# A change to a kernel

A Trainium2 kernel in raw Bass. Each change is traced through the code before it is run; then its result is given, and at the end why.

## The inputs

From the reference program:

~~~python
kernel_name = 'mk_macaron_d1_jaxref_r8_c68d62'
_drawn_inputs = setup_inputs
def setup_inputs(seed: int=0):
    np.random.seed(seed)
    _w = jnp.asarray
    def _L0_attn_setup():
        import jax, jax.numpy as jnp
        import numpy as np
        SHIFTS = (-32, -16, -4, -1, 1, 4, 16, 32)
        LN_EPS = 1e-05
        key = jax.random.key(seed)
        k_x, k_g, k_v, k_gm, k_bt = jax.random.split(key, 5)
        B, L, D = (4, 512, 128)
        n = len(SHIFTS) + 1
        scale = 1.0 / np.sqrt(D)
        x = jax.random.normal(k_x, (B, L, D), dtype=jnp.float32)
        gate_W = jax.random.normal(k_g, (n * D, D), dtype=jnp.float32) * scale
        value_W = jax.random.normal(k_v, (D, D), dtype=jnp.float32) * scale
        gamma = jnp.ones((D,), dtype=jnp.float32)
        beta = jnp.zeros((D,), dtype=jnp.float32)
        return {'x': x, 'gate_W': gate_W, 'value_W': value_W, 'gamma': gamma, 'beta': beta}
    _L0_attn_in = _L0_attn_setup()
    def _L0_ffn_setup():
        import jax, jax.numpy as jnp
        import numpy as np
        HIDDEN = 128
        NUM_EXPERTS = 8
        TOP_K = 2
        key = jax.random.key(seed)
        k_x, k_r, k_w1, k_w2 = jax.random.split(key, 4)
        x = jax.random.normal(k_x, (4, 256, HIDDEN), dtype=jnp.float32)
        router_w = jax.random.normal(k_r, (NUM_EXPERTS, HIDDEN), dtype=jnp.float32) * HIDDEN ** (-0.5)
        w1 = jax.random.normal(k_w1, (NUM_EXPERTS, HIDDEN, 2 * HIDDEN), dtype=jnp.float32) * HIDDEN ** (-0.5)
        w2 = jax.random.normal(k_w2, (NUM_EXPERTS, 2 * HIDDEN, HIDDEN), dtype=jnp.float32) * (2 * HIDDEN) ** (-0.5)
        return {'x': x, 'router_w': router_w, 'w1': w1, 'w2': w2}
    _L0_ffn_in = _L0_ffn_setup()
    _d = {'L0_attn_x': _L0_attn_in['x'], 'L0_attn_gate_W': _L0_attn_in['gate_W'], 'L0_attn_value_W': _L0_attn_in['value_W'], 'L0_attn_gamma': _L0_attn_in['gamma'], 'L0_attn_beta': _L0_attn_in['beta'], 'L0_ffn_router_w': _L0_ffn_in['router_w'], 'L0_ffn_w1': _L0_ffn_in['w1'], 'L0_ffn_w2': _L0_ffn_in['w2']}
    _x0 = _d['L0_attn_x']
    _d['L0_attn_x'] = jax.random.normal(jax.random.fold_in(jax.random.key(seed), 1), (4, 1024, 128), dtype=_x0.dtype)
    del _x0
    return _d
def setup_inputs(seed=0):
    import zlib
    import numpy as np
    out = dict(_drawn_inputs(seed))
    spreads = {'L0_attn_gamma': (1.0, 0.2), 'L0_attn_beta': (0.0, 0.1)}
    factors = {}
    for name, (base, spread) in spreads.items():
        noise = np.random.default_rng([zlib.crc32(name.encode()), seed]).standard_normal(out[name].shape)
        drawn = base * np.exp(spread * noise) if base else spread * noise
        out[name] = jnp.asarray(drawn.astype(out[name].dtype))
    for name, factor in factors.items():
        out[name] = (out[name] * factor).astype(out[name].dtype)
    return out
~~~

## The kernel

This version passes the check below. Parts that the changes do not touch are left out, as marked.

~~~python
from contextlib import ExitStack
import concourse.bass as bass
from concourse import mybir
F32 = mybir.dt.float32
F32R = mybir.dt.float32r
ALU = mybir.AluOpType
ACT = mybir.ActivationFunctionType
AX_X = mybir.AxisListType.X
P = 128
SHIFTS = (0, -32, -16, -4, -1, 1, 4, 16, 32)
LN_EPS = 1e-05
BELOW_ALL = -3.0e38
def macaron_program(nc, x_in, gate_W, value_W, gamma, beta, router_w, w1, w2, out):
    BATCH, SEQ, D = x_in.shape
    E, _, FF = w1.shape
    T = BATCH * SEQ
    BLK = 512
    TPB = BLK // P
    NB = T // BLK
    BPS = SEQ // BLK
    FH = FF // P
    NS = len(SHIFTS)
    U = NS + 1
    HALO = max(SHIFTS)
    LAG = 3
    HB = 4
    TPS = SEQ // P
# ... lines 28 to 30 left out
    POOL_UNITS = (2, 5, 8)
    DVE_UNITS = tuple(u for u in range(1, U) if u not in POOL_UNITS)
    NPU, NDU = len(POOL_UNITS), len(DVE_UNITS)
    x_tiles = x_in.rearrange("b s d -> (b s) d").rearrange("(n p) d -> p n d", p=P)
    out_tiles = out.rearrange("b s d -> (b s) d").rearrange("(n p) d -> p n d", p=P)
    def zero(n):
        return isinstance(n, int) and n == 0
    with ExitStack() as ctx:
        def sb(name, shape, dt=F32):
            return ctx.enter_context(nc.sbuf_tensor(name, shape, dt))
        def psum(name, shape):
            return ctx.enter_context(nc.psum_tensor(name, shape, F32))
        def sem(name):
            return ctx.enter_context(nc.semaphore(name))
        x_res = sb("x_res", [P, NB * TPB, D])
        xT_hi = sb("xT_hi", [P, NB, BLK], F32R)
        xT_lo = sb("xT_lo", [P, NB, BLK], F32R)
        w1_hi = sb("w1_hi", [P, E, FF], F32R)
        w1_lo = sb("w1_lo", [P, E, FF], F32R)
        w2_hi = sb("w2_hi", [P, E, FH, D], F32R)
# ... lines 51 to 58 stand in the diff
        h_lo = sb("h_lo", [P, HB, FH, BLK], F32R)
# ... lines 60 to 70 stand in the diff
        rt_raw = sb("rt_raw", [E, D])
        ident = sb("ident", [P, P])
        gamma_b = sb("gamma_b", [P, D])
        beta_b = sb("beta_b", [P, D])
        stats = sb("stats", [P, 2, TPB, 6])
        mv = sb("mv", [P, 2, TPB, 2])
        veps = sb("veps", [P, 2, TPB])
        rstd = sb("rstd", [P, 2, TPB])
        stats_o = sb("stats_o", [P, TPS, 6])
# ... lines 80 to 86 left out
        rank = sb("rank", [P, TPB, E])
        top = sb("top", [P, 8, TPB])
        pick = sb("pick", [P, 6, TPB, E])
        w16 = sb("w16", [P, TPB, 2 * E])
        ps_up = psum("ps_up", [P, 2, FH, BLK])
        ps_out = psum("ps_out", [P, 2, BLK])
        ps_t = psum("ps_t", [P, TPB, P])
        ps_r = psum("ps_r", [P, BLK])
        ps_y, ps_w = ps_out[:, 0, :], ps_out[:, 1, :]
        logits = ps_r[:, :].rearrange("p (t c) -> p t c", c=P)[:, :, 0:E]
# ... lines 97 to 103 stand in the diff
        s_sel, s_rank, s_pad = sem("sel_ready"), sem("rank_ready"), sem("rows_cleared")
        s_rtT, s_rts = sem("router_turned"), sem("router_split")
        s_w1h, s_w1l, s_w2h, s_w2l = (sem(n) for n in ("w1_hi_ready", "w1_lo_ready", "w2_hi_ready", "w2_lo_ready"))
        s_mixT, s_mixh, s_mixl = sem("mixw_turned"), sem("mixw_hi_ready"), sem("mixw_lo_ready")
        class Norm:
            def __init__(self, n):
# ... lines 110 to 116 stand in the diff
        s_yT, s_yt, s_xnew = sem("yT_copied"), sem("y_turned"), sem("x_updated")
        s_mm, s_v, s_gate, s_dg, s_pg, s_dl, s_pl = (
            sem(n) for n in ("mix_product_done", "value_copied", "gate_ready", "dve_gate_used", "pool_gate_used", "dve_mix_link", "pool_mix_link"))
        s_psum_p, s_mixed, s_ot, s_ol, s_ostat, s_oveps, s_orstd, s_nb, s_z, s_zg, s_xb, s_xmix = (
# ... lines 121 to 126 stand in the diff
        @block.sync
        def _(sp):
            sp.dma_start(x_res[:, 0:TPB, :], x_tiles[:, 0:TPB, :]).then_inc(s_x0, 16)
# ... lines 130 to 133 left out
            sp.dma_start(mix_raw[:, 1:U, :], gate_W.rearrange("(u e) d -> e u d", e=P)).then_inc(s_mixw, 16)
            sp.dma_start(x_res[:, TPB:, :], x_tiles[:, TPB:, :]).then_inc(s_x1, 16)
            sp.dma_start(gamma_b[:], gamma.rearrange("(a d) -> a d", a=1).partition_broadcast(P)).then_inc(s_gb, 16)
            sp.dma_start(beta_b[:], beta.rearrange("(a d) -> a d", a=1).partition_broadcast(P)).then_inc(s_gb, 16)
            with sp.Fori(0, NB) as b:
                sp.wait_ge(s_xnew, b + NB + 1)
                sp.dma_start(out_tiles[:, bass.ds(b * TPB, TPB), :], xblk(b)).then_inc(s_out, 16)
            sp.wait_ge(s_out, 16 * NB)
        @block.tensor
        def _(pe):
            def turn_x(s, xn, n, free):
                pe.wait_ge(s.xn, n + 1)
                for sm, v in free:
                    pe.wait_ge(sm, v)
# ... lines 148 to 164 stand in the diff
                for j in range(TPB):
                    t = pe.transpose(ps_r[0:2 * E, j * P:(j + 1) * P], w16[:, j, :], ident[:])
                t.then_inc(s_wt, 1)
            def up(b, e, g, warm):
                if warm:
                    pe.wait_ge(s_gelu, g - 1)
                for k in range(FH):
                    w = slice(k * P, (k + 1) * P)
                    pe.matmul(ps_up[:, e % 2, k, :], w1_hi[:, e, w], xT_hi[:, bass.ds(b, 1), :], start=True, stop=False)
                    pe.matmul(ps_up[:, e % 2, k, :], w1_hi[:, e, w], xT_lo[:, bass.ds(b, 1), :], start=False, stop=False)
                    t = pe.matmul(ps_up[:, e % 2, k, :], w1_lo[:, e, w], xT_hi[:, bass.ds(b, 1), :], start=False, stop=True)
                t.then_inc(s_up, 1)
            def spread(e, g, n, par):
                if e == 0:
                    pe.wait_ge(s_wT, n + 1)
                if not zero(g):
                    pe.wait_ge(s_scaled, g)
                pe.matmul(ps_w, sel[:, e, :], wT[:, bass.ds(par, 1), :], start=True, stop=True).then_inc(s_bc, 1)
            def down(e, g, n):
                pe.wait_ge(s_hi, g + 1)
                pe.wait_ge(s_lo, g + 1)
# ... lines 186 to 192 left out
            def turn_y(n, free):
                pe.wait_ge(s_yT, n + 1)
                for sm, v in free:
                    pe.wait_ge(sm, v)
                for j in range(TPB):
                    t = pe.transpose(ps_t[:, j, :], yT[:, j * P:(j + 1) * P], ident[:])
                t.then_inc(s_yt, 1)
            def ffn_block(layer, b, first, last, second=False):
                n = layer * NB + b
                cold = first and layer == 0
                for e in range(E):
                    g = n * E + e
                    if first and e == 0:
                        pe.wait_ge(nf.split, 2 * n + 2)
                    if cold and e % 2 == 0:
                        pe.wait_ge(s_w1l, e // 2 + 1)
                    up(b, e, g, not (cold and e < 2))
                    if cold and e == 0:
# ... lines 211 to 218 stand in the diff
                        down(e - LAG, g - LAG, n)
                    elif not first:
                        down(e - LAG + E, g - LAG, n - 1)
                    if e == 2 and not last:
                        if cold:
# ... lines 224 to 231 stand in the diff
                    if e == 3 and not first:
                        if not last:
                            free = [(nf.split, 2 * n + 4)]
                        else:
# ... lines 236 to 242 stand in the diff
                    if e == 7 and not last:
                        turn_weights(n + 1)
            def ffn_layer(layer):
                ffn_block(layer, 0, True, False)
                if layer == 0:
                    ffn_block(layer, 1, False, False, second=True)
                with pe.Fori(2 - layer, NB - 1) as b:
                    ffn_block(layer, b, False, False)
                ffn_block(layer, NB - 1, False, True)
# ... lines 252 to 260 stand in the diff
                elif r == 1:
                    pe.wait_ge(s_mixl, 1)
                else:
                    pe.wait_ge(nf.split, 4)
                for k, u in enumerate(MIXW_ROUNDS[r]):
                    t = pe.transpose(ps_t[:, k, :], mix_raw[:, u, :], ident[:])
                t.then_inc(s_mixT, 1)
            def turn_mixed(i):
                pe.wait_ge(s_mixed, i + 1)
# ... lines 270 to 311 stand in the diff
            with pe.Fori(1, BATCH - 1) as i:
# ... lines 313 to 335 stand in the diff
                act.wait_ge(s_up, g + 1)
                if warm:
                    act.wait_ge(s_scaled, g - 1)
                act.activation(gelu_h[:, e % 2, :, :], ps_up[:, e % 2, :, :], ACT.Gelu).then_inc(s_gelu, 1)
            def h_round(e, g, warm):
                act.wait_ge(s_scaled, g + 1)
                if warm:
                    act.wait_ge(s_down, g - HB + 1)
                act.activation(h_hi[:, e % HB, :, :], scaled_h[:, e % HB, :, :], ACT.Copy).then_inc(s_hi, 1)
            def y_copy(n):
                act.wait_ge(s_down, (n + 1) * E)
                if not zero(n):
                    act.wait_ge(s_yt, n)
                act.activation(yT[:], ps_y, ACT.Copy).then_inc(s_yT, 1)
            def ffn_block(layer, b, first, last):
                n = layer * NB + b
                cold = first and layer == 0
                for e in range(E):
                    g = n * E + e
                    if e == 0 and not first:
                        weights_copy(n, b % 2)
                    if e == 3 and not last:
# ... lines 358 to 365 stand in the diff
                        mix_weights_round(MIXW_STEPS.index(e - 1))
                    gelu(e, g, not (cold and e < 2))
                    if cold and e == 0:
                        weights_copy(0, 0)
                    if e == 6 and not last:
# ... lines 371 to 376 stand in the diff
                ffn_block(layer, 0, True, False)
                with act.Fori(1, NB - 1) as b:
                    ffn_block(layer, b, False, False)
# ... lines 380 to 388 stand in the diff
                act.activation(mix_hi[:, us[0]:us[-1] + 1, :], ps_t[:, 0:len(us), :], ACT.Copy).then_inc(s_mixh, 1)
            def normalise_out(i):
                act.wait_ge(s_nb, i + 1)
                act.wait_ge(s_ot, i + 1)
# ... lines 393 to 405 stand in the diff
                        act.wait_ge(s_dg, (i - turn) * NDU + DVE_UNITS.index(prev) + 1)
                act.activation(scaled_h[:, (u - 1) % HB, :, :], ps_up[:, u % 2, :, :], ACT.Sigmoid).then_inc(s_gate, 1)
            def value_copy(i, first):
                act.wait_ge(s_mm, i * U + 1)
                v = v_pad[:, bass.ds(i % 2, 1), :].rearrange("p a c -> p (a c)")
                pv = ps_up[:, 0, :, :].rearrange("p k c -> p (k c)")
                act.activation(v[:, HALO:HALO + SEQ], pv, ACT.Copy)
                act.activation(v[:, 0:HALO], pv[:, SEQ - HALO:SEQ], ACT.Copy)
# ... lines 414 to 427 stand in the diff
            act.wait_ge(s_w1, 16)
# ... lines 429 to 443 stand in the diff
            def norm_stats(s, w, xb, n):
                for j in range(TPB):
                    t = dve.bn_stats(stats[:, w, j, :], xb(j))
                t.then_inc(s.link, 1)
                dve.wait_ge(s.link, n + 1)
                dve.memset(wait_pad[:], 0.0)
                for j in range(TPB):
                    t = dve.bn_aggr(mv[:, w, j, :], stats[:, w, j, :])
                t.then_inc(s.stat, 1)
            def norm_apply(s, w, xb, xn, n):
                dve.wait_ge(s.rstd, n + 1)
                for j in range(TPB):
                    t = dve.tensor_scalar(xn[:, j, :], xb(j), mv[:, w, j, 0:1], rstd[:, w, j:j + 1], ALU.subtract, ALU.mult)
                t.then_inc(s.xn, 1)
            def norm_split(s, b, n):
                dve.wait_ge(s.split, 2 * n + 1)
                src = ps_t[:, :, :].rearrange("p j c -> p (j c)")
                hi = xT_hi[:, bass.ds(b, 1), :].rearrange("p a c -> p (a c)")
                lo = xT_lo[:, bass.ds(b, 1), :].rearrange("p a c -> p (a c)")
                dve.tensor_tensor(lo, src, hi.bitcast(F32), ALU.subtract).then_inc(s.split, 1)
# ... lines 464 to 469 left out
            def best(n):
                v1, r1, v2, r2, gap = (top[:, k, :] for k in range(5))
                k1, s1, lg2, k2, s2 = (pick[:, k, :, :] for k in range(5))
                dve.wait_ge(s_lgt, n + 1)
                link(dve.tensor_reduce(v1, logits, AX_X, ALU.max), n, 1)
                link(dve.tensor_tensor(k1, logits, spread_e(v1), ALU.is_equal), n, 2)
                link(dve.tensor_tensor(k1, k1, rank[:], ALU.mult), n, 3)
                link(dve.tensor_reduce(r1, k1, AX_X, ALU.max), n, 4)
                link(dve.tensor_tensor(s1, k1, spread_e(r1), ALU.is_equal), n, 5)
                link(dve.scalar_tensor_tensor(lg2, s1, BELOW_ALL, logits, ALU.mult, ALU.add), n, 6)
            def second_best(n):
                v1, r1, v2, r2, gap = (top[:, k, :] for k in range(5))
                k1, s1, lg2, k2, s2 = (pick[:, k, :, :] for k in range(5))
                link(dve.tensor_reduce(v2, lg2, AX_X, ALU.max), n, 7)
                dve.tensor_tensor(gap, v1, v2, ALU.subtract).then_inc(s_gap, 1)
                link(dve.tensor_tensor(k2, lg2, spread_e(v2), ALU.is_equal), n, 8)
                link(dve.tensor_tensor(k2, k2, rank[:], ALU.mult), n, 9)
                link(dve.tensor_reduce(r2, k2, AX_X, ALU.max), n, 10)
                link(dve.tensor_tensor(s2, k2, spread_e(r2), ALU.is_equal), n, 11)
            def expert_weights(n):
                th, wa, wb = (top[:, k, :] for k in (5, 6, 7))
                s1, s2, wsum = pick[:, 1, :, :], pick[:, 4, :, :], pick[:, 5, :, :]
                dve.wait_ge(s_tanh, n + 1)
                link(dve.tensor_scalar(wa, th, 0.25, 0.25, ALU.mult, ALU.add), n, 12)
                link(dve.tensor_scalar(wb, th, -0.25, 0.25, ALU.mult, ALU.add), n, 13)
                link(dve.tensor_tensor(s1, s1, spread_e(wa), ALU.mult), n, 14)
                link(dve.tensor_tensor(s2, s2, spread_e(wb), ALU.mult), n, 15)
                link(dve.tensor_tensor(wsum, s1, s2, ALU.add), n, 16)
                link(dve.tensor_copy(w16[:, :, 0:E].bitcast(F32R), wsum), n, 17)
                dve.tensor_tensor(w16[:, :, E:2 * E], wsum, w16[:, :, 0:E], ALU.subtract).then_inc(s_w16, 1)
            def mix_weights_rest(r):
# ... lines 501 to 503 left out
                dve.tensor_tensor(mix_lo[:, w, :], ps_t[:, 0:len(us), :], mix_hi[:, w, :].bitcast(F32), ALU.subtract).then_inc(s_mixl, 1)
            def scale_h(e, g, warm):
                dve.wait_ge(s_gelu, g + 1)
                dve.wait_ge(s_bc, g + 1)
                if warm:
                    dve.wait_ge(s_lo, g - HB + 1)
                w = ps_w.unsqueeze(1).broadcast_to([P, FH, BLK])
                dve.tensor_tensor(scaled_h[:, e % HB, :, :], gelu_h[:, e % 2, :, :], w, ALU.mult).then_inc(s_scaled, 1)
            def residual(b, n):
                dve.wait_ge(s_yt, n + 1)
                dve.tensor_tensor(xblk(b), ps_t[:], xblk(b), ALU.add).then_inc(s_xnew, 1)
            def xtile(b):
                return lambda j: x_res[:, bass.ds(b * TPB + j, 1), :].rearrange("p a d -> p (a d)")
            def ffn_block(layer, b, first, last):
                n = layer * NB + b
                cold = first and layer == 0
                for e in range(E):
# ... lines 521 to 526 left out
                    if not last:
# ... lines 528 to 535 left out
                        if e == 4:
                            best(n + 1)
                    if e == 3 and not first:
                        residual(b - 1, n - 1)
                    if layer == 0 and not first:
                        if e == 3:
                            dve.wait_ge(s_xnew, n)
                            dve.memset(wait_pad[:], 0.0)
                            norm_stats(nm, 1, xtile(b - 1), b - 1)
                        if e == 5:
                            norm_apply(nm, 1, xtile(b - 1), xn_mix, b - 1)
                        if e == 7:
                            norm_split(nm, b - 1, b - 1)
                    if not last:
                        if e == 5:
                            second_best(n + 1)
                        if e == 6:
# ... lines 553 to 559 stand in the diff
                with dve.Fori(1, NB - 1) as b:
# ... lines 561 to 610 stand in the diff
                    dve.wait_ge(s_z, i)
                dve.memset(wait_pad[:], 0.0)
                for j in range(TPS):
                    t = dve.bn_aggr(mv_o[:, j, :], stats_o[:, j, :])
                t.then_inc(s_ostat, 1)
            def mix_bias(i):
                dve.wait_ge(s_orstd, i + 1)
                dve.scalar_tensor_tensor(nbias_o[:], mv_o[:, :, 0], -1.0, rstd_o[:], ALU.mult, ALU.mult).then_inc(s_nb, 1)
            def mix_residual(i):
                dve.wait_ge(s_zg, i + 1)
                dve.wait_ge(s_xb, i + 1)
                xs = x_res[:, bass.ds(i * TPS, TPS), :]
                dve.tensor_tensor(xs, xs, z_mix[:], ALU.add).then_inc(s_xmix, 1)
# ... lines 624 to 637 stand in the diff
            norm_split(nf, 0, 0)
            dve.wait_ge(s_const, 2)
            dve.tensor_copy(sel[:], sel_raw[:]).then_inc(s_sel, 1)
            dve.wait_ge(s_rank, 1)
            best(0)
            second_best(0)
            expert_weights(0)
            ffn_layer(0)
            mix_gates(0, True)
# ... lines 647 to 655 stand in the diff
        @block.gpsimd
        def _(pool):
            def norm_rstd(s, w, n):
                pool.wait_ge(s.stat, n + 1)
                pool.tensor_tensor(veps[:, w, :], mv[:, w, :, 1], eps_c[:, 0:TPB], ALU.add).then_inc(s.veps, 1)
                pool.wait_ge(s.veps, n + 1)
                pool.tensor_tensor(rstd[:, w, :], veps[:, w, :], m_half[:, 0:TPB], ALU.pow).then_inc(s.rstd, 1)
            def h_rest(e, g, warm):
                pool.wait_ge(s_hi, g + 1)
                if warm:
                    pool.wait_ge(s_down, g - HB + 1)
                pool.tensor_tensor(h_lo[:, e % HB, :, :], scaled_h[:, e % HB, :, :], h_hi[:, e % HB, :, :].bitcast(F32),
                                   ALU.subtract).then_inc(s_lo, 1)
            def ffn_block(layer, b, first, last):
                n = layer * NB + b
                cold = first and layer == 0
                for e in range(E):
                    g = n * E + e
                    if e == 0 and not last:
                        norm_rstd(nf, 0, n + 1)
# ... lines 676 to 681 stand in the diff
                    ffn_block(layer, b, False, False)
                ffn_block(layer, NB - 1, False, True)
            def mix_gates(i, first, last=False):
                v = v_pad[:, bass.ds(i % 2, 1), :].rearrange("p a c -> p (a c)")
                pool.wait_ge(s_v, i + 1)
                for m, u in enumerate(POOL_UNITS):
                    pool.wait_ge(s_gate, i * NS + u)
                    if m == 0 and not first:
                        pool.wait_ge(s_mixed, i)
                    if m > 1:
                        pool.wait_ge(s_pl, i * (NPU - 2) + m - 1)
# ... lines 693 to 709 stand in the diff
            def out_rstd(i):
                pool.wait_ge(s_ostat, i + 1)
                pool.tensor_tensor(veps_o[:], mv_o[:, :, 1], eps_c[:], ALU.add).then_inc(s_oveps, 1)
                pool.wait_ge(s_oveps, i + 1)
                pool.tensor_tensor(rstd_o[:], veps_o[:], m_half[:], ALU.pow).then_inc(s_orstd, 1)
            def times_gamma(i):
                pool.wait_ge(s_z, i + 1)
                pool.tensor_tensor(z_mix[:], z_mix[:], gamma_b[:].unsqueeze(1).broadcast_to([P, TPS, D]), ALU.mult).then_inc(s_zg, 1)
            pool.memset(ident[:], 0.0)
# ... lines 719 to 722 left out
            pool.affine_select(out=ident[:], in_=ident[:], compare_op=ALU.not_equal, fill=1.0,
                               base=0, pattern=[[-1, P]], channel_multiplier=1).then_inc(s_const, 1)
            norm_rstd(nf, 0, 0)
# ... lines 726 to 731 left out
            for c in range(0, E, 2):
                if c in (0, 2):
                    pool.wait_ge(s_w1h, 1 + c // 2)
                pool.tensor_tensor(w1_lo[:, c:c + 2, :], w1_raw[:, c:c + 2, :], w1_hi[:, c:c + 2, :].bitcast(F32),
                                   ALU.subtract).then_inc(s_w1l, 1)
            pool.wait_ge(s_w2h, 1)
            for c in range(0, E, 2):
# ... lines 739 to 754 stand in the diff
    import numpy as _np
    import concourse.bacc as _bacc
# ... lines 757 to 769 left out
~~~

## The check

Each version is built for the chip and then run in the instruction-level simulator with its race detector on. The run must end, and the outputs must be finite and agree with the reference within bounds. A version can fail by a data race, a semaphore race, a deadlock, NaN or inf, wrong values, a read of memory that it has not written, or a refusal by the build. The simulator fills memory that was never written with NaN and refuses most reads of bytes that still belong to an earlier tile.

## Change 1, to the kernel above

~~~diff
--- before.py
+++ after.py
@@ -51,8 +51,8 @@
         w2_lo = sb("w2_lo", [P, E, FH, D], F32R)
         mix_hi = sb("mix_hi", [P, U, P], F32R)
         mix_lo = sb("mix_lo", [P, U, P], F32R)
-        rt_hi = sb("rt_hi", [P, E], F32R)
-        rt_lo = sb("rt_lo", [P, E], F32R)
+        rtT = sb("rtT", [P, E])
+        xT_full = sb("xT_full", [P, BLK])
         gelu_h = sb("gelu_h", [P, 2, FH, BLK])
         scaled_h = sb("scaled_h", [P, HB, FH, BLK])
         h_hi = sb("h_hi", [P, HB, FH, BLK], F32R)
@@ -60,11 +60,11 @@
         pool_mix = sb("pool_mix", [P, 2, SEQ])
         v_pad = sb("v_pad", [P, 2, SEQ + 2 * HALO])
         mixed = sb("mixed", [P, SEQ])
+        prod_2 = sb("prod_2", [P, SEQ])
         z_mix = sb("z_mix", [P, TPS, D])
         xn_ffn = sb("xn_ffn", [P, TPB, D])
         xn_mix = sb("xn_mix", [P, TPB, D])
         yT = sb("yT", [P, BLK])
-        lgT = sb("lgT", [P, BLK])
         wT = sb("wT", [P, 2, BLK], F32R)
         sel = sb("sel", [P, E, P], F32R)
         sel_raw = sb("sel_raw", [P, E, P])
@@ -97,7 +97,8 @@
         w1_raw = scaled_h[:, 0:2, :, :].rearrange("p a k c -> p (a k c)").rearrange("p (e f) -> p e f", e=E)
         w2_raw = scaled_h[:, 2:4, :, :].rearrange("p a k c -> p (a k c)").rearrange("p (e k d) -> p e k d", e=E, k=FH)
         mix_raw = pool_mix[:, :, :].rearrange("p a c -> p (a c)")[:, 0:U * D].rearrange("p (u d) -> p u d", u=U)
-        acc_d, prod_d = gelu_h[:, 0, :, :].rearrange("p k c -> p (k c)"), gelu_h[:, 1, :, :].rearrange("p k c -> p (k c)")
+        acc_d = gelu_h[:, 0, :, :].rearrange("p k c -> p (k c)")
+        prod_d = (gelu_h[:, 1, :, :].rearrange("p k c -> p (k c)"), prod_2[:])
         acc_p, prod_p = pool_mix[:, 0, :], pool_mix[:, 1, :]
         s_x0, s_x1, s_w1, s_w2, s_rt, s_mixw, s_gb = (sem(n) for n in ("x0_in", "x1_in", "w1_in", "w2_in", "rt_in", "mixw_in", "gb_in"))
         s_zero, s_const = sem("consts_cleared"), sem("consts_ready")
@@ -110,7 +111,7 @@
                 self.link, self.stat, self.veps, self.rstd, self.xn, self.turned, self.split = (
                     sem(f"{n}_{k}") for k in ("link", "stats_ready", "veps_ready", "rstd_ready", "xn_ready", "turned", "split"))
         nf, nm = Norm("ffn"), Norm("mix")
-        s_lg, s_lgT, s_lgt = sem("logitsT_ready"), sem("logitsT_copied"), sem("logits_ready")
+        s_xf, s_lgt = sem("xT_full_ready"), sem("logits_ready")
         s_tl, s_gap, s_tanh, s_w16, s_wt, s_wT = (sem(n) for n in ("top_link", "gap_ready", "tanh_ready", "w16_ready", "wT_turned", "wT_ready"))
         s_up, s_bc, s_gelu, s_scaled, s_hi, s_lo, s_down = (
             sem(n) for n in ("up_done", "weights_spread", "gelu_done", "scaled_done", "h_hi_done", "h_lo_done", "down_done"))
@@ -121,6 +122,10 @@
             sem(n) for n in ("pool_sum_ready", "mixed_ready", "mixed_turned", "out_link", "out_stats_ready", "out_veps_ready",
                              "out_rstd_ready", "out_bias_ready", "z_ready", "z_gamma_ready", "x_beta_ready", "x_mixed"))
         s_out = sem("out_stored")
+        def turned_mix(i, j):
+            if isinstance(i, int) and i == BATCH - 1:
+                return ps_t[:, j, :] if j < TPB else ps_r[:, (j - TPB) * P:(j - TPB + 1) * P]
+            return ps_out[:, j // TPB, (j % TPB) * P:(j % TPB + 1) * P]
         def xblk(b):
             return x_res[:, bass.ds(b * TPB, TPB), :]
         block = ctx.enter_context(nc.Block())
@@ -148,17 +153,12 @@
                 for j in range(TPB):
                     t = pe.transpose(ps_t[:, j, :], xn[:, j, :], ident[:])
                 t.then_inc(s.turned, 1)
-            def router(b, n):
-                pe.wait_ge(nf.split, 2 * n + 2)
+            def router(n):
+                pe.wait_ge(s_xf, n + 1)
                 if not zero(n):
                     pe.wait_ge(s_wT, n)
-                pe.matmul(ps_r[0:E, :], rt_hi[:], xT_hi[:, bass.ds(b, 1), :], start=True, stop=False)
-                pe.matmul(ps_r[0:E, :], rt_hi[:], xT_lo[:, bass.ds(b, 1), :], start=False, stop=False)
-                pe.matmul(ps_r[0:E, :], rt_lo[:], xT_hi[:, bass.ds(b, 1), :], start=False, stop=True).then_inc(s_lg, 1)
-            def turn_logits(n):
-                pe.wait_ge(s_lgT, n + 1)
                 for j in range(TPB):
-                    t = pe.transpose(ps_r[:, j * P:(j + 1) * P], lgT[:, j * P:(j + 1) * P], ident[:])
+                    t = pe.matmul(ps_r[:, j * P:j * P + E], xT_full[:, j * P:(j + 1) * P], rtT[:], start=True, stop=True)
                 t.then_inc(s_lgt, 1)
             def turn_weights(n):
                 pe.wait_ge(s_w16, n + 1)
@@ -211,8 +211,6 @@
                         turn_weights(0)
                     if cold and e in MIXW_STEPS:
                         turn_mix_weights(MIXW_STEPS.index(e))
-                    if e == 4 and not last:
-                        turn_logits(n + 1)
                     if e >= LAG:
                         if cold and (e - LAG) % 2 == 0:
                             pe.wait_ge(s_w2l, (e - LAG) // 2 + 1)
@@ -224,8 +222,8 @@
                             free = [(s_mixl, 2)]
                         elif second and layer == 0:
                             free = [(s_mixl, 3)]
-                        elif first or second:
-                            free = []
+                        elif first:
+                            free = [(s_z, BATCH)]
                         else:
                             free = [(nm.split, 2 * b - 2)] if layer == 0 else [(s_xnew, n - 1)]
                         turn_x(nf, xn_ffn, n + 1, free)
@@ -236,7 +234,7 @@
                             free = [(nm.split, 2 * b - 2)] if layer == 0 else [(s_xnew, n - 1)]
                         turn_y(n - 1, free)
                     if e == 3 and not last:
-                        router(b + 1, n + 1)
+                        router(n + 1)
                     if e == 6 and layer == 0 and not first:
                         turn_x(nm, xn_mix, b - 1, [(s_xnew, b)])
                     spread(e, g, n, b % 2)
@@ -252,9 +250,10 @@
                 n = layer * NB + NB - 1
                 for e in range(E - LAG, E):
                     down(e, n * E + e, n)
-                turn_y(n, [(nm.split, 2 * NB - 2)] if layer == 0 else [(s_xnew, n)])
-                if layer == 0:
-                    turn_x(nm, xn_mix, NB - 1, [(s_xnew, NB)])
+                    if layer == 0 and e < E - 1:
+                        mix_unit(0, e - (E - LAG), True)
+                if layer == 1:
+                    turn_y(n, [(s_xnew, n)])
             def turn_mix_weights(r):
                 if r == 0:
                     pe.wait_ge(s_mixw, 32)
@@ -270,42 +269,45 @@
                 if not zero(i):
                     pe.wait_ge(s_z, i)
                 for j in range(TPS):
-                    t = pe.transpose(ps_out[:, j // TPB, (j % TPB) * P:(j % TPB + 1) * P], mixed[:, j * P:(j + 1) * P], ident[:])
+                    t = pe.transpose(turned_mix(i, j), mixed[:, j * P:(j + 1) * P], ident[:])
                 t.then_inc(s_ot, 1)
+            def mix_unit(i, u, first):
+                if first and u < 2:
+                    pe.wait_ge(s_gelu, NB * E - 1 + u)
+                elif u == 0:
+                    pe.wait_ge(s_gate, i * NS - 1)
+                elif u == 1:
+                    pe.wait_ge(s_gate, i * NS)
+                elif u == 2:
+                    pe.wait_ge(s_v, i + 1)
+                else:
+                    pe.wait_ge(s_gate, i * NS + u - 2)
+                for k in range(BPS):
+                    if u == 0:
+                        pe.wait_ge(nm.split, 4 * i + 2 * k + 2)
+                    xb = bass.ds(i * BPS + k, 1)
+                    pe.matmul(ps_up[:, u % 2, k, :], mix_hi[:, u, :], xT_hi[:, xb, :], start=True, stop=False)
+                    pe.matmul(ps_up[:, u % 2, k, :], mix_hi[:, u, :], xT_lo[:, xb, :], start=False, stop=False)
+                    t = pe.matmul(ps_up[:, u % 2, k, :], mix_lo[:, u, :], xT_hi[:, xb, :], start=False, stop=True)
+                t.then_inc(s_mm, 1)
             def mix_seq(i, first, last=False):
-                for u in range(U):
+                for u in range(2 if first else 0, U):
+                    if first and u == 3:
+                        turn_y(NB - 1, [(nm.split, 2 * NB - 2)])
                     if last and u == 5:
-                        turn_x(nf, xn_ffn, NB, [(nm.split, 2 * NB)])
+                        turn_x(nf, xn_ffn, NB, [])
                     if last and u == 7:
-                        router(0, NB)
-                    if last and u == 9:
-                        turn_logits(NB)
-                    q = i * U + u
-                    if not (first and u < 2):
-                        if u == 0:
-                            pe.wait_ge(s_gate, i * NS - 1)
-                        elif u == 1:
-                            pe.wait_ge(s_gate, i * NS)
-                        elif u == 2:
-                            pe.wait_ge(s_v, i + 1)
-                        else:
-                            pe.wait_ge(s_gate, i * NS + u - 2)
-                    for k in range(BPS):
-                        if u == 0:
-                            pe.wait_ge(nm.split, 4 * i + 2 * k + 2)
-                        xb = bass.ds(i * BPS + k, 1)
-                        pe.matmul(ps_up[:, u % 2, k, :], mix_hi[:, u, :], xT_hi[:, xb, :], start=True, stop=False)
-                        pe.matmul(ps_up[:, u % 2, k, :], mix_hi[:, u, :], xT_lo[:, xb, :], start=False, stop=False)
-                        t = pe.matmul(ps_up[:, u % 2, k, :], mix_lo[:, u, :], xT_hi[:, xb, :], start=False, stop=True)
-                    t.then_inc(s_mm, 1)
-                    if u == 4 and not first:
+                        router(NB)
+                    mix_unit(i, u, first)
+                    if u == 2 and not first:
                         turn_mixed(i - 1)
+                if first:
+                    turn_x(nm, xn_mix, NB - 1, [(s_xnew, NB)])
             pe.wait_ge(s_const, 1)
             pe.wait_ge(s_rt, 16)
             pe.transpose(ps_t[:, 0, 0:E], rt_raw[:], ident[0:E, 0:E]).then_inc(s_rtT, 1)
-            turn_x(nf, xn_ffn, 0, [(s_rts, 2)])
-            router(0, 0)
-            turn_logits(0)
+            turn_x(nf, xn_ffn, 0, [(s_rts, 1)])
+            router(0)
             pe.wait_ge(s_sel, 1)
             ffn_layer(0)
             mix_seq(0, True)
@@ -313,23 +315,25 @@
                 mix_seq(i, False)
             mix_seq(BATCH - 1, False, last=True)
             turn_weights(NB)
+            pe.wait_ge(nf.split, 2 * NB + 2)
+            pe.wait_ge(s_wT, NB + 1)
             turn_mixed(BATCH - 1)
-            pe.wait_ge(s_z, BATCH)
             ffn_layer(1)
         @block.scalar
         def _(act):
-            def logits_copy(n):
-                if zero(n):
-                    act.wait_ge(s_pad, 2)
-                act.wait_ge(s_lg, n + 1)
-                act.activation(lgT[0:E, :], ps_r[0:E, :], ACT.Copy).then_inc(s_lgT, 1)
             def gap_tanh(n):
                 act.wait_ge(s_gap, n + 1)
                 act.activation(top[:, 5, :], top[:, 4, :], ACT.Tanh, scale=0.5).then_inc(s_tanh, 1)
             def norm_round(s, b, n):
                 act.wait_ge(s.turned, n + 1)
+                if s is nf:
+                    if not zero(n):
+                        act.wait_ge(s_lgt, n)
+                    act.activation(xT_full[:], ps_t[:].rearrange("p t c -> p (t c)"), ACT.Copy).then_inc(s_xf, 1)
                 act.activation(xT_hi[:, bass.ds(b, 1), :], ps_t[:], ACT.Copy).then_inc(s.split, 1)
             def weights_copy(n, par):
+                if zero(n):
+                    act.wait_ge(s_pad, 1)
                 act.wait_ge(s_wt, n + 1)
                 act.activation(wT[0:2 * E, bass.ds(par, 1), :], ps_r[0:2 * E, :], ACT.Copy).then_inc(s_wT, 1)
             def gelu(e, g, warm):
@@ -358,8 +362,6 @@
                         norm_round(nf, b + 1, n + 1)
                     if e == LAG and not first:
                         y_copy(n - 1)
-                    if e == 4 and not last:
-                        logits_copy(n + 1)
                     if e == 7 and layer == 0 and not first:
                         norm_round(nm, b - 1, b - 1)
                     if cold and e - 1 in MIXW_STEPS:
@@ -371,6 +373,8 @@
                         gap_tanh(n + 1)
                     if e >= 1:
                         h_round(e - 1, g - 1, not (cold and e - 1 < HB))
+                        if layer == 1 and first and e == 1:
+                            normalise_out(BATCH - 1)
                     elif not first:
                         h_round(E - 1, g - 1, True)
             def ffn_layer(layer):
@@ -380,9 +384,8 @@
                 ffn_block(layer, NB - 1, False, True)
                 n = layer * NB + NB - 1
                 h_round(E - 1, n * E + E - 1, True)
-                y_copy(n)
-                if layer == 0:
-                    norm_round(nm, NB - 1, NB - 1)
+                if layer == 1:
+                    y_copy(n)
             def mix_weights_round(r):
                 us = MIXW_ROUNDS[r]
                 act.wait_ge(s_mixT, r + 1)
@@ -393,13 +396,15 @@
                 if not zero(i):
                     act.wait_ge(s_xmix, i)
                 for j in range(TPS):
-                    t = act.activation(z_mix[:, j, :], ps_out[:, j // TPB, (j % TPB) * P:(j % TPB + 1) * P], ACT.Identity,
+                    t = act.activation(z_mix[:, j, :], turned_mix(i, j), ACT.Identity,
                                        bias=nbias_o[:, j:j + 1], scale=rstd_o[:, j:j + 1])
                 t.then_inc(s_z, 1)
             def gate(i, u, first):
                 act.wait_ge(s_mm, i * U + u + 1)
                 prev, turn = (u - HB, 0) if u > HB else ({1: 9, 2: 6, 3: 7, 4: 8}[u], 1)
-                if not (first and turn):
+                if first and turn:
+                    act.wait_ge(s_lo, NB * E - HB + u)
+                else:
                     if prev in POOL_UNITS:
                         act.wait_ge(s_pg, (i - turn) * NPU + POOL_UNITS.index(prev) + 1)
                     else:
@@ -414,14 +419,16 @@
                 act.activation(v[:, HALO + SEQ:], pv[:, 0:HALO], ACT.Copy).then_inc(s_v, 1)
             def mix_seq(i, first, last=False):
                 value_copy(i, first)
+                if first:
+                    y_copy(NB - 1)
                 for u in range(1, U):
                     gate(i, u, first)
+                    if not first and u == 4:
+                        normalise_out(i - 1)
                     if last and u == 5:
                         norm_round(nf, 0, NB)
-                    if last and u == 7:
-                        logits_copy(NB)
-                if not first:
-                    normalise_out(i - 1)
+                if first:
+                    norm_round(nm, NB - 1, NB - 1)
                 if last:
                     gap_tanh(NB)
                     weights_copy(NB, 0)
@@ -429,15 +436,12 @@
             act.activation(w1_hi[:, 0:2, :], w1_raw[:, 0:2, :], ACT.Copy).then_inc(s_w1h, 1)
             act.activation(w1_hi[:, 2:E, :], w1_raw[:, 2:E, :], ACT.Copy).then_inc(s_w1h, 1)
             norm_round(nf, 0, 0)
-            logits_copy(0)
             gap_tanh(0)
             ffn_layer(0)
-            act.wait_ge(s_lo, NB * E)
             mix_seq(0, True)
             with act.Fori(1, BATCH - 1) as i:
                 mix_seq(i, False)
             mix_seq(BATCH - 1, False, last=True)
-            normalise_out(BATCH - 1)
             ffn_layer(1)
         @block.vector
         def _(dve):
@@ -553,7 +557,7 @@
                             expert_weights(n + 1)
                     if cold and e in MIXW_STEPS:
                         mix_weights_rest(MIXW_STEPS.index(e))
-                    if layer == 1 and first and e == 4:
+                    if layer == 1 and first and e == 6:
                         mix_residual(BATCH - 1)
             def ffn_layer(layer):
                 ffn_block(layer, 0, True, False)
@@ -561,50 +565,67 @@
                     ffn_block(layer, b, False, False)
                 ffn_block(layer, NB - 1, False, True)
                 n = layer * NB + NB - 1
-                residual(NB - 1, n)
-                if layer == 0:
+                if layer == 1:
+                    residual(NB - 1, n)
+            def gated(i, m, first):
+                u = DVE_UNITS[m]
+                if m == 0 and not first:
+                    dve.wait_ge(s_mixed, i)
+                if m > 2:
+                    dve.wait_ge(s_dl, i * (NDU - 1) + m - 2)
+                dve.wait_ge(s_gate, i * NS + u)
+                v = v_pad[:, bass.ds(i % 2, 1), :].rearrange("p a c -> p (a c)")
+                g = scaled_h[:, (u - 1) % HB, :, :].rearrange("p k c -> p (k c)")
+                vs = v[:, HALO + SHIFTS[u - 1]:HALO + SHIFTS[u - 1] + SEQ]
+                dve.tensor_tensor(prod_d[m % 2] if m else acc_d, g, vs, ALU.mult).then_inc(s_dg, 1)
+            def add_gated(i, m):
+                dve.wait_ge(s_dg, i * NDU + m + 1)
+                if m > 1:
+                    dve.wait_ge(s_dl, i * (NDU - 1) + m - 1)
+                dve.tensor_tensor(acc_d, acc_d, prod_d[m % 2], ALU.add).then_inc(s_dl, 1)
+            def mix_gates(i, first, last=False):
+                dve.wait_ge(s_v, i + 1)
+                gated(i, 0, first)
+                if first:
+                    residual(NB - 1, NB - 1)
+                else:
+                    mix_stats(i - 1)
+                if last:
+                    norm_stats(nf, 0, xtile(0), NB)
+                gated(i, 1, first)
+                if first:
                     dve.wait_ge(s_xnew, NB)
                     norm_stats(nm, 1, xtile(NB - 1), NB - 1)
-                    norm_apply(nm, 1, xtile(NB - 1), xn_mix, NB - 1)
-                    norm_split(nm, NB - 1, NB - 1)
-            MIX_LINKS = 2 * NDU - 1
-            def mix_gates(i, first, last=False):
-                v = v_pad[:, bass.ds(i % 2, 1), :].rearrange("p a c -> p (a c)")
-                dve.wait_ge(s_v, i + 1)
-                for m, u in enumerate(DVE_UNITS):
-                    if m == 0 and not first:
-                        dve.wait_ge(s_mixed, i)
-                    if m > 1:
-                        dve.wait_ge(s_dl, i * (NDU - 1) + m - 1)
-                    dve.wait_ge(s_gate, i * NS + u)
-                    g = scaled_h[:, (u - 1) % HB, :, :].rearrange("p k c -> p (k c)")
-                    vs = v[:, HALO + SHIFTS[u - 1]:HALO + SHIFTS[u - 1] + SEQ]
-                    dve.tensor_tensor(acc_d if m == 0 else prod_d, g, vs, ALU.mult).then_inc(s_dg, 1)
-                    if m > 0:
-                        dve.wait_ge(s_dg, i * NDU + m + 1)
-                        dve.tensor_tensor(acc_d, acc_d, prod_d, ALU.add).then_inc(s_dl, 1)
-                    if m == 1 and not first:
-                        mix_stats(i - 1)
-                    if m == 3 and not first:
+                for m in range(2, NDU):
+                    gated(i, m, first)
+                    add_gated(i, m - 1)
+                    if m == 2 and last:
+                        norm_apply(nf, 0, xtile(0), xn_ffn, NB)
+                    if m == 2 and not first:
                         mix_bias(i - 1)
-                    if last:
-                        if m == 0:
-                            norm_stats(nf, 0, xtile(0), NB)
-                        if m == 2:
-                            norm_apply(nf, 0, xtile(0), xn_ffn, NB)
-                        if m == 3:
-                            norm_split(nf, 0, NB)
+                    if m == 3 and last:
+                        norm_split(nf, 0, NB)
+                    if m == 4 and last:
+                        best(NB)
+                        second_best(NB)
+                    if m == 4 and first:
+                        norm_apply(nm, 1, xtile(NB - 1), xn_mix, NB - 1)
+                if last:
+                    expert_weights(NB)
+                add_gated(i, NDU - 1)
                 dve.wait_ge(s_dl, (i + 1) * (NDU - 1))
                 dve.wait_ge(s_psum_p, i + 1)
                 if not first:
                     dve.wait_ge(s_ot, i)
                 dve.tensor_tensor(mixed[:], acc_d, acc_p, ALU.add).then_inc(s_mixed, 1)
-                if not first:
+                if first:
+                    norm_split(nm, NB - 1, NB - 1)
+                else:
                     mix_residual(i - 1)
             def mix_stats(i):
                 dve.wait_ge(s_ot, i + 1)
                 for j in range(TPS):
-                    t = dve.bn_stats(stats_o[:, j, :], ps_out[:, j // TPB, (j % TPB) * P:(j % TPB + 1) * P])
+                    t = dve.bn_stats(stats_o[:, j, :], turned_mix(i, j))
                 t.then_inc(s_ol, 1)
                 dve.wait_ge(s_ol, i + 1)
                 if not zero(i):
@@ -624,14 +645,11 @@
             for e in range(E):
                 t = dve.memset(rank[:, :, e:e + 1], float(E - e))
             t.then_inc(s_rank, 1)
-            dve.memset(lgT[:], 0.0).then_inc(s_pad, 1)
             dve.memset(wT[:].bitcast(F32), 0.0).then_inc(s_pad, 1)
             dve.wait_ge(s_x0, 16)
             norm_stats(nf, 0, lambda j: x_res[:, j, :], 0)
             dve.wait_ge(s_rtT, 1)
-            dve.tensor_copy(rt_hi[:], ps_t[:, 0, 0:E]).then_inc(s_rts, 1)
-            dve.wait_ge(s_rts, 1)
-            dve.tensor_tensor(rt_lo[:], ps_t[:, 0, 0:E], rt_hi[:].bitcast(F32), ALU.subtract).then_inc(s_rts, 1)
+            dve.tensor_copy(rtT[:], ps_t[:, 0, 0:E]).then_inc(s_rts, 1)
             norm_apply(nf, 0, lambda j: x_res[:, j, :], xn_ffn, 0)
             dve.wait_ge(s_w2, 16)
             dve.tensor_copy(w2_hi[:], w2_raw).then_inc(s_w2h, 1)
@@ -647,9 +665,6 @@
             with dve.Fori(1, BATCH - 1) as i:
                 mix_gates(i, False)
             mix_gates(BATCH - 1, False, last=True)
-            best(NB)
-            second_best(NB)
-            expert_weights(NB)
             mix_stats(BATCH - 1)
             mix_bias(BATCH - 1)
             ffn_layer(1)
@@ -676,6 +691,10 @@
                     if e == 4 and layer == 0 and not first:
                         norm_rstd(nm, 1, b - 1)
                     h_rest(e, g, not (cold and e < HB))
+                    if layer == 1 and first and e == 1:
+                        times_gamma(BATCH - 1)
+                    if layer == 1 and first and e == 3:
+                        add_beta(BATCH - 1)
             def ffn_layer(layer):
                 ffn_block(layer, 0, True, False)
                 with pool.Fori(1, NB - 1) as b:
@@ -693,17 +712,19 @@
                     g = scaled_h[:, (u - 1) % HB, :, :].rearrange("p k c -> p (k c)")
                     vs = v[:, HALO + SHIFTS[u - 1]:HALO + SHIFTS[u - 1] + SEQ]
                     pool.tensor_tensor(acc_p if m == 0 else prod_p, g, vs, ALU.mult).then_inc(s_pg, 1)
+                    if m == 0 and last:
+                        norm_rstd(nf, 0, NB)
+                    if m == 0 and not first:
+                        add_beta(i - 1)
+                        out_rstd(i - 1)
+                    if m == 1 and first:
+                        norm_rstd(nm, 1, NB - 1)
+                    if m == NPU - 1 and not first:
+                        times_gamma(i - 1)
                     if m > 0:
                         pool.wait_ge(s_pg, i * NPU + m + 1)
                         t = pool.tensor_tensor(acc_p, acc_p, prod_p, ALU.add)
                         t.then_inc(s_psum_p if m == NPU - 1 else s_pl, 1)
-                    if m == 1 and not first:
-                        out_rstd(i - 1)
-                    if last and m == 0:
-                        norm_rstd(nf, 0, NB)
-                if not first:
-                    add_beta(i - 1)
-                    times_gamma(i - 1)
             def add_beta(i):
                 xs = x_res[:, bass.ds(i * TPS, TPS), :]
                 pool.tensor_tensor(xs, xs, beta_b[:].unsqueeze(1).broadcast_to([P, TPS, D]), ALU.add).then_inc(s_xb, 1)
@@ -739,16 +760,12 @@
                 pool.tensor_tensor(w2_lo[:, c:c + 2, :, :], w2_raw[:, c:c + 2, :, :], w2_hi[:, c:c + 2, :, :].bitcast(F32),
                                    ALU.subtract).then_inc(s_w2l, 1)
             ffn_layer(0)
-            norm_rstd(nm, 1, NB - 1)
             pool.wait_ge(s_gb, 32)
-            pool.wait_ge(s_xnew, NB)
             mix_gates(0, True)
             with pool.Fori(1, BATCH - 1) as i:
                 mix_gates(i, False)
             mix_gates(BATCH - 1, False, last=True)
             out_rstd(BATCH - 1)
-            add_beta(BATCH - 1)
-            times_gamma(BATCH - 1)
             ffn_layer(1)
 _INS = ['L0_attn_x', 'L0_attn_gate_W', 'L0_attn_value_W', 'L0_attn_gamma', 'L0_attn_beta', 'L0_ffn_router_w', 'L0_ffn_w1', 'L0_ffn_w2']
 def kernel(**inputs):
~~~

### Trace

1. The hunks in order.
- SBUF: `rt_hi`/`rt_lo` become `rtT`; `lgT` goes; `xT_full` (2 KiB) and `prod_2` (4 KiB) come. `prod_d` becomes a pair.
- Semaphores: `s_xf` replaces `s_lg`/`s_lgT`; `s_pad` now reaches 1. `turned_mix` puts batch 3 in `ps_t`/`ps_r`.
- PE: fp32 router straight into `ps_r`; `turn_logits` goes; `mix_unit(0,0)` and `(0,1)` move between the last downs; the last `turn_y` and `turn_x(nm)` move into `mix_seq(0)`.
- ACT: `xT_full` copy in `norm_round`; `y_copy(7)` moves; gates wait `s_lo` singly; `normalise_out` moves to u == 4, the last one into layer 1.
- DVE: gates split into `gated`/`add_gated`; residual, norm and top-2 work is spread among them.
- Pool: out steps move; the `s_xnew` wait goes.

Constants: NB=8, E=8, U=10, NS=9, NDU=6 (1,3,4,6,7,9), NPU=3.

2. Space. Named tensors come to roughly 197 KiB plus under 2 KiB of small ones; the Trainium skill gives about 208 KiB usable on its SBUF page. Growth is about 4 KiB, and the margin exceeds 5 KiB.

3. Router operands. The stationary operand is `xT_full[:, 128 columns]` [d, token], the moving one `rtT` [d, 8], both fp32, giving [token, 8] at `ps_r[:, j*P:j*P+E]`. The `logits` view reads exactly columns t*128..+8. Each j has `start=True` on disjoint columns of one bank, and nothing accumulates, so the bit clearing harms nothing. `rtT` is written by `tensor_copy(...).then_inc(s_rts, 1)`, and `turn_x(nf, xn_ffn, 0, [(s_rts, 1)])` precedes the router.

4. Does `xT_full` get overwritten early? `norm_round(nf, .., n)` waits `s_lgt >= n`, so router n-1 has finished; n=0 has no earlier reader. For n=8, s_lgt 8 counts routers 0..7. `ps_r` itself is freed by `s_wT >= n`, the copy of the earlier turned weights, and best(n-1) precedes `s_w16` on DVE.

5. The removed `wait_ge(nf.split, 2*n+2)` in `router` also protected later `up` reads of `xT_hi`/`xT_lo`, since `up` only waits itself when `first and e == 0`. Who now covers block n+1? In a middle block, `turn_y` at e == 3 waits `nf.split, 2*n+4`. In block 0 of layer 0, mix-weight round 2 waits `nf.split, 4`. In block 0 of layer 1 (n=8), `turn_y` is skipped, so no direct wait for 20 exists. There `turn_weights(9)` at e == 7 waits `s_w16 >= 10`. `expert_weights` is issued by DVE after `norm_split(9)`: the split's call is in left-out lines, but `residual` at e == 3 in ordinary blocks waits `s_yt`, which needs that split, so it cannot stand after it in the printed order. DVE is a strict FIFO and the chain of `link` and `s_tanh` waits stands between. The split had itself waited for ACT's `xT_hi`. The read is ordered, and so is reuse of `ps_t` in block 1.

6. Tail of layer 0. PE runs down(5), mix_unit 0, down(6), mix_unit 1, down(7). Unit 0 writes `ps_up` slot 0, last read by gelu 62: waits `s_gelu >= 63`. Unit 1 waits 64. xT blocks 0 and 1 need nm.split 2 and 4, waited. ACT takes `value_copy(0)` on s_mm 1, then `y_copy(7)` on s_down 64, which PE and Pool reach without later ACT work. Unit 2 waits `s_v >= 1` before reusing slot 0.

7. Is `scaled_h` free at the first gates? gate u writes slot u-1, last holding g=60+u-1; `s_lo >= 60+u` means h_lo of that g is done, and Pool had waited for `s_hi`. For u=5, turn is 0 and `s_dg >= 1` applies.

8. Batch 0 stalls. PE's `turn_y(7)` after unit 2 waits s_yT 8 and nm.split 14, the last `ps_t` user. DVE `residual(7)` follows `gated(0,0)` and needs s_yt 8; no gate beyond 1 is needed. `norm_stats` follows gate 3; Pool's `norm_rstd(nm,1,7)` comes after its u=5 product; `norm_apply` is at m == 4. PE's final `turn_x(nm)` waits for s_xnew 8, ACT rounds after gate 9, DVE splits after `mixed`. Every edge points to something already issued.

9. DVE buffers. m=1 uses `prod_2`, m=2 `gelu_h` slot 1. `gated` for m>2 waits `s_dl >= 5i+m-2`, the add that read the same buffer. `add_gated` waits both its product and the prior sum. Adds 1..4 run in the loop and 5 after it, so all six terms enter; the final wait is `5(i+1)`.

10. Batch 1. PE `turn_mixed(0)` after unit 2; DVE `mix_stats(0)` after `gated(1,0)`; Pool `out_rstd(0)` after its first product; DVE `mix_bias(0)` after u=4; ACT `normalise_out(0)` after gate 4. Gate 4 does not need `s_nb`, so no cycle. Pool `times_gamma` waits `s_z`, and `mix_residual` waits `s_zg` and `s_xb`.

11. Pool's dropped `s_xnew >= 8`: could `add_beta(0)` race with a residual? It touches blocks 0 and 1 only, whose residual and norm reads precede nm.split 4, hence the mix products and gates Pool waits on. Block 7 is touched by `add_beta(3)`, much later.

12. Last batch. `turn_x(nf, .., 8, [])` has no free wait, yet unit (3,0) has waited nm.split 16, so `ps_t` is free. `best(8)` at m == 4 needs router(8), issued before unit 7. `expert_weights` needs tanh, after gate 9, which needs only s_pg for u=5. Pool is not held by that.

13. Batch 3 in `ps_t`/`ps_r`: PE waits nf.split 18 and s_wT 9 before `turn_mixed(3)`, which also waits s_z 3, freeing `ps_out` for layer 1. The readers finish by s_z 4; `turn_x(nf,9)` at e == 2 waits `(s_z, BATCH)`, and router(9) comes later. ACT supplies it at e == 1, depending on scale_h(64) and `mix_bias(3)`, both before. Pool's `times_gamma` at e == 1 and `add_beta` at e == 3 precede DVE's e == 6 residual without needing it.

14. Weighing. `weights_copy(0)` still waits for the cleared `wT` by `s_pad, 1`. The riskiest access is the layer 1 block 1 read of xT without a direct split wait, closed by `pe.wait_ge(s_w16, n + 1)` in `turn_weights`. No fault found; the forecast is a pass, with some doubt over lines not printed.

Verdict before the run: it passes the check (chance of passing: 84 in 100).

### Result

The version passed the check.

## Why change 1 passed

A near version failed with a data race:

~~~text
PsumBankConflict: PSUM bank conflict (core 0): PE WRITE(ps_r) and the earlier Activation READ(ps_r) both use PSUM bank 7, partitions 0-31, and nothing orders them: the earlier instruction is Activation instruction #257 and engine PE is only synchronized with Activation instructions through #256.
Prior Instruction I-2113 : ACT Activation wait:S[wT_turned]>=9 out=[dt.float32r@wT_set:[[1024, 16], [1, 512]]] in=[dt.float32@ps_r_set:[[512, 16], [1, 512]], 0, 1, 0] func=ActivationFunctionType.Copy  update:S[wT_ready]++1
[cut]
~~~

From that version to this one:

~~~diff
--- before.py
+++ after.py
@@ -316,4 +316,6 @@
             mix_seq(BATCH - 1, False, last=True)
             turn_weights(NB)
+            pe.wait_ge(nf.split, 2 * NB + 2)
+            pe.wait_ge(s_wT, NB + 1)
             turn_mixed(BATCH - 1)
             ffn_layer(1)
~~~

The easiest place to break is the end of batch 3's PE work. `turned_mix` now puts batch 3 into `ps_t` and `ps_r`, which the work for layer 1's first block has just used: `turn_weights(NB)` writes `ps_r`, and ACT's `weights_copy(NB, 0)` then reads it into `wT`. PE's following `turn_mixed(BATCH - 1)` writes `ps_r` for j from 4 to 7.

Queue order on PE says nothing about ACT's read. `pe.wait_ge(s_wT, NB + 1)` orders it: `weights_copy(8)` is the ninth increment of `s_wT`.

The near version lacks this wait. Its message names a PE write of `ps_r` against an Activation Copy that waits `S[wT_turned]>=9` and updates `wT_ready`, in bank 7, with PE synchronized only through Activation #256 while the read is #257. That is this copy.

The other added wait, `nf.split` at 18, guards `ps_t`. No run shows it to be needed, and `s_w16` at 9, waited in `turn_weights(8)`, comes after `norm_split(nf, 0, NB)` on DVE.

The rule is the message's, and the Trainium skill's PSUM page agrees: two engines must not touch one bank and quadrant at once. That the near version would collide on a chip was not run.

The trace in hindsight. The forecast was right. Step 13 decided it: "PE waits nf.split 18 and s_wT 9 before `turn_mixed(3)`" names both waits that the near version lacks; the one on `s_wT` orders the access in the message.

One step is false in a word. Step 12 says gate 9 "needs only s_pg for u=5"; it also waits `s_mm` at 3*10 + 9 + 1 = 40. PE's unit 9 supplies that after gate 7, so no cycle follows.

Step 14 named another access, the `xT` read in layer 1 block 1, as riskiest. Step 5 rested partly on left-out lines for the place of `norm_split(9)`, though it inferred the order from printed waits. The pass settles that doubt, the space total and the deadlock questions for the simulator.

To carry over. When a change moves an output into PSUM banks that other work has just used, list the last access to each bank, read or write, on every other engine and find the writer's wait that shows that access complete, directly or through a chain of waits.
